# A change to a kernel

A Trainium2 kernel in raw Bass. Each change is traced through the code before it is run; then its result is given, and at the end why.

## The inputs

From the reference program:

~~~python
kernel_name = 'mk_seq_postln_d2_jaxref_r8_15b184'
~~~

The reference program's inputs, by name, type and shape:

~~~text
L0_attn_x: float32 [4, 1024, 128]
L0_attn_Wqkv: float32 [384, 128]
L0_attn_Wout: float32 [128, 128]
L0_ffn_Wg: float32 [8, 128]
L0_ffn_W1: float32 [8, 256, 128]
L0_ffn_W2: float32 [8, 256, 128]
L0_ffn_W3: float32 [8, 128, 256]
L1_attn_w_qkv: float32 [384, 128]
L1_attn_w_out: float32 [128, 128]
L1_attn_b_out: float32 [128]
L1_ffn_rW1: float32 [128, 256]
L1_ffn_rb1: float32 [256]
L1_ffn_rW2: float32 [256, 4]
L1_ffn_rb2: float32 [4]
L1_ffn_We1: float32 [4, 128, 512]
L1_ffn_be1: float32 [4, 512]
L1_ffn_We2: float32 [4, 512, 128]
L1_ffn_be2: float32 [4, 128]
~~~

## The kernel

This version passes the check below. Parts that the changes do not touch are left out, as marked.

~~~python
from contextlib import ExitStack
import numpy as np
import concourse.bass as bass
from concourse import mybir
ALU = mybir.AluOpType
ACT = mybir.ActivationFunctionType
AXX = mybir.AxisListType.X
F32 = mybir.dt.float32
F32R = mybir.dt.float32r
U32 = mybir.dt.uint32
P = 128
B, T, D, H = 4, 1024, 128, 16
DK = D // H
NTOK = B * T
CH = 512
TPC = CH // P
# ... lines 17 to 24 left out
E1, F1 = 4, 512
NH = E0 * F0 // P
# ... lines 27 to 37 left out
HB = 4
LATE = (0, 2)
HALVES = 3 * DK
SUMS = H * CH // P
class Causal:
# ... lines 43 to 93 left out
    def order_of(self, n):
        out = []
        for k in range(2):
            for bk, (_, parts) in enumerate(self.slots[n]):
                for qc, kt, j, off, w in parts[k:k + 1]:
                    out.append((bk, j, kt, (qc + 1) * CH - w, w, off))
# ... lines 100 to 113 left out
        self.S = len(self.steps)
# ... lines 115 to 152 left out
class Chain:
    def __init__(self, eng, sem):
        self.eng, self.sem, self.base, self.n = eng, sem, 0, 0
    def at(self, base):
        self.base, self.n = base, 0
    def link(self, ins, apart=None):
        self.n += 1
        ins.then_inc(self.sem, 1)
        self.eng.wait_ge(self.sem, self.base + self.n)
        if apart is not None:
            self.eng.sem_inc(apart, 1)
def build_program(nc, d, out):
    with ExitStack() as ctx:
        def sb(name, shape, dt=F32):
            return ctx.enter_context(nc.sbuf_tensor(name, shape, dt))
        def sem(name):
            return ctx.enter_context(nc.semaphore(name))
        with ExitStack() as overlay:
            bank = [overlay.enter_context(nc.psum_tensor(f"bank{i}", [P, CH], F32)) for i in range(4)]
            pair = [overlay.enter_context(nc.psum_tensor(f"hid_pair{i}", [P, 2, CH], F32)) for i in range(2)]
            hbank = [pair[0][:, 0, :], pair[0][:, 1, :], pair[1][:, 0, :], pair[1][:, 1, :]]
# ... lines 174 to 185 left out
        w_o = [sb(f"w_o{n}", [P, D]) for n in range(2)]
        b_o1 = sb("b_o1", [P, D])
# ... lines 188 to 191 left out
        rw2 = sb("rw2", [P, 2, E1])
        rb2 = sb("rb2", [P, E1])
        be1 = sb("be1", [P, NH])
        be2 = sb("be2", [P, E1])
        x_tm = sb("x_tm", [P, NT, D])
        v_all = sb("v_all", [P, NT, D])
        o_sb = [sb(f"o_sb{h}", [P, CH]) for h in range(CPB)]
        o_raw = sb("o_raw", [P, CH])
        o_rcp = sb("o_rcp", [P, CH])
        s_raw = sb("s_raw", [P, SUMS])
        s_rcp = sb("s_rcp", [P, SUMS])
        xt = [sb(f"xt{i}", [P, CH]) for i in range(2)]
        xt2 = xt[1]
# ... lines 205 to 208 left out
        with ExitStack() as overlay:
            rh = overlay.enter_context(nc.sbuf_tensor("rh", [P, 2, CH], F32))
            hid_lo = [overlay.enter_context(nc.sbuf_tensor(f"hid_lo{i}", [P, CH], F32R)) for i in range(HB)]
            y_tmp = overlay.enter_context(nc.sbuf_tensor("y_tmp", [P, CH], F32))
# ... lines 213 to 217 left out
        rstd = sb("rstd", [P, 2, TPC])
        mhalf = sb("mhalf", [P, TPC])
        euler = sb("euler", [P, TPC * E1])
# ... lines 221 to 225 left out
        e_sm = sb("e_sm", [P, TPC, E1])
# ... lines 227 to 233 left out
        with ExitStack() as overlay:
            def osb(name, shape, dt=F32):
                return overlay.enter_context(nc.sbuf_tensor(name, shape, dt))
            beside_front = osb("beside_front", [P, 8, CH])
            v_st = [osb(f"v_st{p}", [P, KT, HG, SLOT]) for p in range(2)]
            negmax_h = osb("negmax_h", [P, CPB, 2, HG, TPC])
            negmax = osb("negmax", [P, CPB, HG, TPC])
            negmax2 = osb("negmax2", [P, CPB, 2, HG * TPC])
            negmax_t = osb("negmax_t", [P, CPB, SLOT])
# ... lines 243 to 246 left out
        with ExitStack() as overlay:
            x_hi = [osb(f"x_hi{i}", [P, CH], F32R) for i in range(2)]
            x_lo = [osb(f"x_lo{i}", [P, CH], F32R) for i in range(2)]
            ot = osb("ot", [P, CH])
            res = [osb("res0", [P, TPC, D])]
            xs = [osb("xs0", [P, TPC, D])]
            gate_rows = osb("gate_rows", [E0, CH])
            act_s = [osb(f"act_s{i}", [P, CH]) for i in range(2)]
            with ExitStack() as layer_only:
                hid_hi = [layer_only.enter_context(nc.sbuf_tensor(f"hid_hi{i}", [P, CH], F32R)) for i in range(HB)]
            lin_u = [osb(f"lin_u{i}", [P, CH]) for i in range(2)]
            hid = [osb(f"hid{i}", [P, CH]) for i in range(2)]
            gate_all = [osb("gate_all0", [P, 2, CH])]
            y_sb = osb("y_sb", [P, CH])
            res.append(osb("res1", [P, TPC, D]))
            xs.append(osb("xs1", [P, TPC, D]))
            x_out = osb("x_out", [P, TPC, D])
            gate_all += [osb(f"gate_all{k}", [P, 2, CH]) for k in range(1, E0 // 2)]
        q_scr0 = nc.dram_tensor("q_scr0", [B, P, 2, T], F32, kind="Internal").ap()
        k_scr0 = nc.dram_tensor("k_scr0", [B, H, 2, DK, T], F32, kind="Internal").ap()
        q_scr1 = nc.dram_tensor("q_scr1", [B, H, HALVES, T], F32, kind="Internal").ap()
        k_scr1 = nc.dram_tensor("k_scr1", [B, H, HALVES, T], F32, kind="Internal").ap()
        o_scr = [nc.dram_tensor(f"o_scr{n}", [B, G, P, T], F32, kind="Internal").ap() for n in range(2)]
        rcp_scr = [nc.dram_tensor(f"rcp_scr{n}", [2, P, SUMS], F32, kind="Internal").ap() for n in range(2)]
        gate_scr = nc.dram_tensor("gate_scr", [2, E0, CH], F32, kind="Internal").ap()
        aug_scr = nc.dram_tensor("aug_scr", [2, CPB, P, SLOT], F32, kind="Internal").ap()
# ... lines 273 to 287 left out
        class Stage:
            def __init__(self, n):
                self.x_turned = sem(f"st{n}_x_turned")
                self.xt_ready = sem(f"st{n}_xt_ready")
# ... lines 292 to 302 left out
                self.norm = sem(f"st{n}_norm")
                self.o_loaded = sem(f"st{n}_o_loaded")
# ... lines 305 to 307 left out
                self.ot_ready = sem(f"st{n}_ot_ready")
                self.o_proj = sem(f"st{n}_o_proj")
# ... lines 310 to 316 left out
                self.gate_in = [sem(f"st{n}_gate_in{k}") for k in range((E0, E1)[n - 1] // 2)]
                self.h_ready = sem(f"st{n}_h_ready")
                self.x_upper = sem(f"st{n}_x_upper")
# ... lines 320 to 322 left out
                self.y_done = sem(f"st{n}_y_done")
                self.y_saved = sem(f"st{n}_y_saved")
                self.y_turned = sem(f"st{n}_y_turned")
                self.stats = sem(f"st{n}_stats")
                self.rstd = sem(f"st{n}_rstd")
                self.stats2 = sem(f"st{n}_stats2")
# ... lines 329 to 332 left out
                self.pool_chain = sem(f"st{n}_pool_chain")
# ... lines 334 to 337 left out
                    self.rot_sum = sem("st1_rot_sum")
                    self.qk_ready = sem("st1_qk_ready")
                    self.v_ready = sem("st1_v_ready")
                    self.xt2_turned = sem("st1_xt2_turned")
                    self.xt2_ready = sem("st1_xt2_ready")
                else:
                    self.rh_ready = sem("st2_rh_ready")
# ... lines 345 to 351 stand in the diff
        CONSTS = [(bound, "bound"), (iota8, "iota8"), (w_o[0], "w_o0"), (w_o[1], "w_o1")]
        WEIGHTS = [(w_qkv1, "w_qkv1"), (wg, "wg"), (w3, "w3"), (rw1, "rw1"), (rb1, "rb1"), (rw2, "rw2"),
                   (be1, "be1"), (be2, "be2")]
        ALL_CONSTS = 16 * len(CONSTS)
        ALL_W = 16 * (len(WEIGHTS) + 2)
        x_tiles = d["x"].rearrange("(t p) c -> p t c", p=P)
# ... lines 358 to 416 left out
        def dve_clip(dve, L, i, n):
            dve.wait_ge(L.exp_done, L.N * i + n + 1)
            for kind, bk, many in L.clips[n]:
# ... lines 420 to 431 left out
                if edge is not None:
# ... lines 433 to 459 left out
        def dve_causal(dve, L):
# ... lines 461 to 464 left out
            dve_rcp(dve, stages[1], 0)
# ... lines 466 to 475 left out
        def pool_causal(pool, L):
            pool.wait_ge(stages[0].v_saved, 2 + CPB)
# ... lines 478 to 510 left out
        def sp_load_o(sp, st, L, f, b, hh):
# ... lines 512 to 514 left out
            if not isinstance(f, int) or f > 0:
                sp.wait_ge(st.ot_ready, f)
# ... lines 517 to 519 left out
            sp.dma_start(o_raw[:, :], heads_of(L, b, hh)[:, 0:DK, :]).then_inc(st.o_loaded, 16)
            rows = kept.rearrange("(h x) n -> h (x n)", h=H)
            sp.dma_start(o_rcp[:, :], rows[:, None, :].broadcast_to([H, DK, CH])).then_inc(st.o_loaded, 16)
        def sp_causal(sp, L):
# ... lines 524 to 537 left out
            for i in range(4, NG - 2):
                next_round(i, i % 2)
                if i == 5:
                    for t, name in WEIGHTS:
                        sp.dma_start(t[tuple(slice(None) for _ in t.shape)], d[name]).then_inc(w_loaded, 16)
                    sp.dma_start(b_o1[:, :], d["b_o1"].broadcast_to([P, D])).then_inc(w_loaded, 16)
                    sp.dma_start(rb2[:, :], d["rb2"].broadcast_to([P, E1])).then_inc(w_loaded, 16)
# ... lines 545 to 640 left out
        def act_save_o(act, L, i, qc, s):
# ... lines 642 to 644 left out
            nc.scalar.activation(o_sb[qc][:, :], full_o[:, :], ACT.Copy).then_inc(L.o_saved, 1)
        def act_full_round(act, L, i, nxt):
            for s, (qc, kt, q0, w, last_step) in enumerate(L.steps):
# ... lines 648 to 654 left out
                if not nxt and s == RH_AT:
                    act_beside(act, stages[2], plan[1].hidden, None, 0, 0, 1)
# ... lines 657 to 708 left out
        def dve_full(dve, L):
# ... lines 710 to 719 left out
            dve_rcp(dve, stages[2], 0)
            dve_full_round(dve, L, NG - 1, False)
        def pool_fill_values(pool, L):
            pool.wait_ge(stages[1].y_done, 2 * B * SPC)
# ... lines 724 to 728 left out
        def pool_full(pool, L):
            pool.wait_ge(stages[1].v_saved, CPB)
# ... lines 731 to 761 left out
        def sp_full(sp, L):
# ... lines 763 to 777 left out
            sp_load_sums(sp, stages[2], L, 0, 0, 0)
            sp_keep_o(sp, L, NG - 2, 1)
            sp_load_o(sp, stages[2], L, 0, 0, 0)
            sp_load_aug(sp, L, NG - 1, 1, 1)
            sp_load_sums(sp, stages[2], L, 1, 0, 1)
            sp_keep_o(sp, L, NG - 1, 0)
            sp_keep_o(sp, L, NG - 1, 1)
        def pe_turn_tiles(dst, src):
            for t in range(TPC):
                last = nc.tensor.transpose(dst[:, t * P:(t + 1) * P], src[:, t, :], ident[:, :])
            return last
        def pe_qkv(st, w, x, par):
            for a in range(2):
                nc.tensor.matmul(hbank[2 * par + a], w[:, a, :], x[:, :], start=True, stop=True)
            for t in range(TPC):
                last = nc.tensor.matmul(bank[par][:, t * P:(t + 1) * P], x[:, t * P:(t + 1) * P], w[:, 2, :],
# ... lines 794 to 808 left out
            for a in range(2):
                for t, half in enumerate((qk_hi, qk_lo)):
                    n = slice(hh * CH, (hh + 1) * CH)
                    dst = q_scr0[b, :, t, n] if a == 0 else k_scr0[b, :, t, :, n]
                    sp.dma_start(dst, half[2 * hh + a][:, :]).then_inc(st.pair_stored[hh], 16)
        PAIR = 4 * 16
        class Beside:
# ... lines 816 to 826 stand in the diff
        n_exp = [E0, E1]
        h_banks, h_lead = [2, 4], [1, 3]
        y_bank = [bank[0][:, :], bank[1][:, :]]
        def wait_used(eng, signal, count):
            if not isinstance(count, int) or count > 0:
                eng.wait_ge(signal, count)
        def slice_of(n):
            return slice(n * P, (n + 1) * P)
        def pe_hidden(pe, st, c, par, n, layer):
            pe.wait_ge(st.s_done, c * SPC + n + 1)
            if n == 0:
                pe.wait_ge(st.x_lower, c + 1)
            if layer == 0:
                pe.wait_ge(st.u_done, c * SPC + n + 1)
            for k in range(2 if layer == 0 else 1):
                for a, (w, x) in enumerate(((w_hi[k], x_hi[par]), (w_lo[k], x_hi[par]), (w_hi[k], x_lo[par]))):
                    last = nc.tensor.matmul(hbank[2 * k + n % h_banks[layer]], w[:, slice_of(n)], x[:, :], start=(a == 0),
                                            stop=(a == 2))
            last.then_inc(st.h_ready, 1)
        def front_banks(layer, front):
# ... lines 847 to 852 stand in the diff
                if n == pl.y_turn:
                    pe.wait_ge(st.y_saved, back + 2)
                    if layer == 1:
                        pe.wait_ge(st.gate_t, min(back + 2, 2 * B))
                    for t in range(TPC):
                        last = nc.tensor.transpose(bank[3][:, slice_of(t)], y_sb[:, slice_of(t)], ident[:, :])
                    last.then_inc(st.y_turned, 1)
                if n == pl.x2_turn:
                    pe.wait_ge(st.norm2, back + 1)
                    if front is not None:
                        pe.wait_ge(st.gate_pre, front + 1)
                    pe_turn_tiles(bank[2], x_out).then_inc(st.xt2_turned, 1)
                for k, at in enumerate((pl.q, pl.k)):
                    if n == at:
                        pe.wait_ge(st.xt2_ready, back + 1)
                        if k == 1:
                            pe.wait_ge(st.rot_done, 2 * back + 1)
                        for a in range(2):
                            last = nc.tensor.matmul(bank[2 + a][:, :], w_qkv1[:, 2 * k + a, :], xt2[:, :],
                                                    start=True, stop=True)
                        last.then_inc(st.qk_ready, 1)
                if n == pl.v:
                    pe.wait_ge(st.rot_done, 2 * back + 2)
                    for t in range(TPC):
                        last = nc.tensor.matmul(bank[2][:, slice_of(t)], xt2[:, slice_of(t)], w_qkv1[:, 4, :],
                                                start=True, stop=True)
                    last.then_inc(st.v_ready, 1)
            if front is not None:
                lo, hi = front_banks(layer, front)
                if n == pl.o_proj:
                    pe.wait_ge(st.ot_ready, front + 1)
                    if layer == 0 and back is not None:
                        wait_used(pe, st.v_saved, back)
                    for t in range(TPC):
                        last = nc.tensor.matmul(lo[:, slice_of(t)], ot[:, slice_of(t)], w_o[layer][:, :],
                                                start=True, stop=True)
# ... lines 889 to 898 stand in the diff
                    last.then_inc(st.router_h, 1)
                if n == pl.router:
                    if layer == 0:
                        pe.wait_ge(st.xt_ready, front + 1)
                        for t in range(TPC):
                            last = nc.tensor.matmul(lo[:, t * 8:t * 8 + 8], xt[0][:, slice_of(t)], wg[:, :],
                                                    start=True, stop=True)
                    else:
                        pe.wait_ge(st.rh_ready, front + 1)
                        for t in range(TPC):
                            for f in range(2):
                                last = nc.tensor.matmul(lo[:, t * E1:(t + 1) * E1], rh[:, f, slice_of(t)],
# ... lines 911 to 914 left out
        def pe_turn_gates(pe, st, f):
            pe.wait_ge(st.gates, f + 1)
            for t in range(TPC):
                last = nc.tensor.transpose(bank[3][0:E0, slice_of(t)], gts[:, 0, t, :], ident[:, :])
            last.then_inc(st.gates_turned, 1)
        def pe_product(pe, st, c, n):
            pe.wait_ge(st.hid_ready, c * SPC + n + 1)
            nc.tensor.matmul(bank[0][:, :], w3[:, n, :], hid[n % 2][:, :], start=(n == 0),
                             stop=(n == SPC - 1)).then_inc(st.y_done, 1)
        def pe_split_product(pe, st, c, n):
            per = SPC // E1
            e, f = n // per, n % per
            if f == 0:
                wait_used(pe, st.y_used, c * E1 + e - 1)
            pe.wait_ge(st.hid_ready, c * SPC + n + 1)
            hi, lo = hid_hi[n % HB], hid_lo[n % HB]
            for a, (w, x) in enumerate(((w_hi[1], hi), (w_lo[1], hi), (w_hi[1], lo))):
                last = nc.tensor.matmul(y_bank[e % 2], w[:, slice_of(n)], x[:, :], start=(f == 0 and a == 0),
                                        stop=(f == per - 1 and a == 2))
            last.then_inc(st.y_done, 1)
        def pe_chunk(pe, st, c, par, back, front, layer):
            for n in range(SPC):
                pe_beside(pe, st, n, back, front, 1 - par, layer)
                if layer == 1 and n == GATES_AT:
                    pe_turn_gates(pe, st, c)
                lead = n + h_lead[layer]
                if lead < SPC:
                    pe_hidden(pe, st, c, par, lead, layer)
                elif front is not None:
                    pe_hidden(pe, st, front, 1 - par, lead - SPC, layer)
                if layer == 0:
                    if n == 0:
                        pe.wait_ge(st.y_saved, c + 1)
# ... lines 948 to 954 left out
        def pe_early_front(pe, L, s):
            st = stages[2]
# ... lines 957 to 960 left out
        def pe_end(pe, st, layer):
            if layer == 0:
                for n in range(SPC):
# ... lines 964 to 968 left out
            for u in range(B - 1):
                pe_chunk(pe, st, 2 * u + 1, 1, 2 * u, 2 * u + 2, layer)
                pe_chunk(pe, st, 2 * u + 2, 0, 2 * u + 1, 2 * u + 3, layer)
            pe_chunk(pe, st, 2 * B - 1, 1, 2 * B - 2, None, layer)
            for n in range(SPC):
                pe_beside(pe, st, n, 2 * B - 1, None, 0, layer)
                if layer == 0:
                    pe_pair_beside_back(pe, layers[1], n)
        def act_beside(act, st, n, back, front, par, layer):
            pl = plan[layer]
            if back is not None:
                if n == pl.x2_turn:
                    act.wait_ge(st.xt2_turned, back + 1)
                    nc.scalar.activation(xt2[:, :], bank[2][:, :], ACT.Copy).then_inc(st.xt2_ready, 1)
                if layer == 0 and n in (pl.k, pl.v):
                    a = 0 if n == pl.k else 1
                    act.wait_ge(st.rot_sum, 2 * back + a + 1)
                    act.wait_ge(st.done, back + 1)
                    nc.scalar.activation(qk_hi[a][:, :].bitcast(F32R), rot[2 * a][:, :],
                                         ACT.Copy).then_inc(st.halves_hi, 1)
# ... lines 989 to 996 stand in the diff
                        last = nc.scalar.activation(rh[:, f, :], front_banks(layer, front)[f], ACT.Gelu, bias=rb1[:, f:f + 1])
                    last.then_inc(st.rh_ready, 1)
                if layer == 0 and n == pl.router + 1:
                    act.wait_ge(st.gate_pre, front + 1)
                    nc.scalar.activation(p12[:, 1, :], lead[:, :], ACT.Exp).then_inc(st.gate_exp, 1)
                if n == pl.g_turn:
                    act_save_gates(act, st, front)
        def act_save_gates(act, st, f):
            act.wait_ge(st.gates_turned, f + 1)
            wait_used(act, st.gates_kept, 16 * f)
            nc.scalar.activation(gate_rows[:, :], bank[3][0:E0, :], ACT.Copy).then_inc(st.gate_t, 1)
        def act_aside(act, st, c, n, back, front, par, layer):
            act_beside(act, st, n, back, front, par, layer)
        def act_chunk(act, st, c, par, back, front, layer):
            for n in range(SPC):
                act.wait_ge(st.h_ready, c * SPC + n + 1)
                wait_used(act, st.hid_ready, c * SPC + n - 1)
# ... lines 1014 to 1025 stand in the diff
                    act_aside(act, st, c, m, back, front, 1 - par, layer)
                elif not isinstance(c, int) or c > 0:
                    act_aside(act, st, c - 1, m + SPC, None, c, par, layer)
            if layer == 0:
                act.wait_ge(st.y_done, (c + 1) * SPC)
                nc.scalar.activation(y_sb[:, :], bank[0][:, :], ACT.Copy).then_inc(st.y_saved, 1)
        def act_end(act, st, layer):
            for n in range(SPC) if layer == 0 else ():
                act_beside(act, st, n, None, 0, 0, layer)
                if n == plan[layer].o_turn:
                    for k in range(2):
                        act.wait_ge(raw_loaded[k], 16 * (layer + 1))
                        nc.scalar.activation(w_hi[k][:, :], w_raw[k][:, :], ACT.Copy).then_inc(w_upper, 1)
            act_chunk(act, st, 0, 0, None, 1, layer)
            for u in range(B - 1):
                act_chunk(act, st, 2 * u + 1, 1, 2 * u, 2 * u + 2, layer)
                act_chunk(act, st, 2 * u + 2, 0, 2 * u + 1, 2 * u + 3, layer)
            act_chunk(act, st, 2 * B - 1, 1, 2 * B - 2, None, layer)
            for n in range(SPC - LATE[layer], SPC):
                act_aside(act, st, 2 * B - 1, n, None, None, 0, layer)
            for n in range(SPC):
                act_beside(act, st, n, 2 * B - 1, None, 0, layer)
        def dve_stats(c_, x, k, signal):
            for t in range(TPC):
                ins = nc.vector.bn_stats(st6[:, k, t, :], x[:, t, :])
            c_.link(ins, apart)
# ... lines 1052 to 1054 left out
        def dve_normalise(x, o, k):
            for t in range(TPC):
                ins = nc.vector.tensor_scalar(o[:, t, :], x[:, t, :], mv[:, k, t, 0:1], rstd[:, k, t:t + 1],
                                              ALU.subtract, ALU.mult)
            return ins
        def dve_top2(dve, ch, st, c, layer):
            dve.wait_ge(st.router_in, c + 1)
            if layer == 0:
                ch.link(nc.vector.tensor_copy(sc8[:, :, :], bank[2][:, 0:TPC * 8].rearrange("p (t e) -> p t e", e=8)),
# ... lines 1064 to 1066 left out
            else:
                lg = front_banks(1, c)[0][:, 0:TPC * E1].rearrange("p (t e) -> p t e", e=E1)
                ch.link(nc.vector.tensor_tensor(sc8[:, :, 0:E1], lg, rb2[:, None, :].broadcast_to([P, TPC, E1]), ALU.add))
                ch.link(nc.vector.tensor_reduce(lead[:, :], sc8[:, :, 0:E1], AXX, ALU.max))
                nc.vector.tensor_tensor(sc8[:, :, 0:E1], sc8[:, :, 0:E1],
                                        lead[:, :, None].broadcast_to([P, TPC, E1]),
                                        ALU.subtract).then_inc(st.gate_pre, 1)
        def dve_best(ch):
            for t in range(TPC):
                ins = nc.vector.max(mx8[:, t, :], sc8[:, t, :])
            ch.link(ins, apart)
            for t in range(TPC):
                ins = nc.vector.max_index(ix8[:, t, :], mx8[:, t, :], sc8[:, t, :])
            ch.link(ins)
            ch.link(nc.vector.tensor_copy(ixf[:, :, :], ix8[:, :, :]))
        def dve_weights(dve, ch, st, c, layer):
            dve.wait_ge(st.gate_exp, c + 1)
            if layer == 0:
                ch.link(nc.vector.tensor_scalar(p12[:, 0, :], p12[:, 1, :], 1.0, None, ALU.add))
                ch.link(nc.vector.reciprocal(p12[:, 0, :], p12[:, 0, :]))
                ch.link(nc.vector.tensor_tensor(p12[:, 1, :], p12[:, 1, :], p12[:, 0, :], ALU.mult))
            else:
                ch.link(nc.vector.tensor_reduce(lead[:, :], e_sm[:, :, :], AXX, ALU.add))
                ch.link(nc.vector.reciprocal(lead[:, :], lead[:, :]))
                ch.link(nc.vector.tensor_tensor(sc8[:, :, 0:E1], e_sm[:, :, :],
                                                lead[:, :, None].broadcast_to([P, TPC, E1]), ALU.mult), apart)
                dve_best(ch)
                ch.link(nc.vector.tensor_copy(p12[:, :, :], mx8[:, :, 0:2].rearrange("p t k -> p k t")))
        def dve_spread(ch, st):
            ch.link(nc.vector.tensor_tensor(
# ... lines 1097 to 1099 left out
            ch.link(nc.vector.tensor_tensor(gts[:, :, :, :], gts[:, :, :, :],
                                            p12[:, :, :, None].broadcast_to([P, 2, TPC, E0]), ALU.mult))
            nc.vector.tensor_tensor(gts[:, 0, :, :], gts[:, 0, :, :], gts[:, 1, :, :], ALU.add).then_inc(st.gates, 1)
        def dve_beside(dve, st, n, back, front, par, layer):
            pl = plan[layer]
            fc, bc = dve_front[0], dve_back[0]
            if back is not None:
                if n == pl.y_turn:
                    bc.at(back * BACK_LINKS)
                    dve.wait_ge(st.y_turned, back + 1)
                    bc.link(nc.vector.tensor_tensor(res[1][:, :, :], xs[par][:, :, :],
                                                    bank[3][:, :].rearrange("p (t c) -> p t c", c=D), ALU.add))
                    dve_stats(bc, res[1], 1, st.stats2)
                    assert bc.n == BACK_LINKS
                if n == pl.norm2:
                    dve.wait_ge(st.rstd2, back + 1)
                    if layer == 1:
                        dve.wait_ge(st.done, back + 1)
                    dve.sem_inc(apart, 1)
                    dve_normalise(res[1], x_out, 1).then_inc(st.norm2, 1)
                    if layer == 0:
                        dve.wait_ge(st.norm2, back + 1)
                        dve.sem_inc(apart, 1)
                        nc.vector.tensor_copy(x_tm[:, bass.ds(back * TPC, TPC), :],
                                              x_out[:, :, :]).then_inc(st.x_kept, 1)
                for a, at in enumerate((pl.q, pl.k)):
                    if n == at:
                        dve.wait_ge(st.qk_ready, 2 * back + a + 1)
                        half = slice(par * CH, (par + 1) * CH)
                        nc.vector.tensor_tensor(rot[2 * a][:, :], bank[2][:, :], rope_a[:, half], ALU.mult)
                        nc.vector.tensor_tensor(rot[2 * a + 1][:, :], bank[3][:, :], rope_b[:, half],
                                                ALU.mult).then_inc(st.rot_done, 1)
                if n == pl.v:
                    dve.wait_ge(st.v_ready, back + 1)
                    dve.sem_inc(apart, 1)
                    nc.vector.tensor_copy(v_all[:, bass.ds(back * TPC, TPC), :],
                                          bank[2][:, :].rearrange("p (t c) -> p t c", c=D)).then_inc(st.v_saved, 1)
                    for a in range(2):
                        dve.wait_ge(st.halves_hi, 2 * back + a + 1)
                        nc.vector.tensor_tensor(qk_lo[a][:, :].bitcast(F32R), rot[2 * a][:, :], qk_hi[a][:, :],
# ... lines 1140 to 1147 stand in the diff
                    fc.at(front * FRONT_LINKS[layer] + layer)
                    dve.wait_ge(st.o_proj, front + 1)
                    dve.sem_inc(apart, 1)
                    fc.link(nc.vector.tensor_tensor(res[0][:, :, :], x_tm[:, bass.ds(front * TPC, TPC), :],
                                                    front_banks(layer, front)[0].rearrange("p (t c) -> p t c", c=D),
                                                    ALU.add))
                    if layer == 1:
                        fc.link(nc.vector.tensor_tensor(res[0][:, :, :], res[0][:, :, :],
                                                        b_o1[:, None, :].broadcast_to([P, TPC, D]), ALU.add))
                    dve_stats(fc, res[0], 0, st.stats)
                if n == pl.norm:
                    dve.wait_ge(st.rstd, front + 1)
                    dve_normalise(res[0], xs[par], 0).then_inc(st.norm, 1)
# ... lines 1161 to 1168 stand in the diff
                if n == pl.router:
                    dve_top2(dve, fc, st, front, layer)
                if n == pl.weigh:
                    dve_weights(dve, fc, st, front, layer)
                if n == pl.weigh + layer:
                    dve_spread(fc, st)
                    assert fc.n == FRONT_LINKS[layer], fc.n
        BACK_LINKS = 2
        FRONT_LINKS = [11, 14]
        dve_front, dve_back = [None], [None]
        def dve_weigh(dve, st, c, e):
            dve.wait_ge(st.gate_in[e // 2], 16 * (c + 1))
            dve.wait_ge(st.y_done, c * SPC + (e + 1) * (SPC // E1))
            if e == 0:
                wait_used(dve, st.y_turned, c)
            elif e > 1:
# ... lines 1185 to 1194 stand in the diff
                e = n // per
                if layer == 0:
                    if e % 2 == 0 and n % per == 0:
                        dve.wait_ge(st.gate_in[e // 2], 16 * (c + 1))
                    wait_used(dve, st.y_done, c * SPC + n - 1)
                    dve.wait_ge(st.h_ready, c * SPC + n + 1)
                    nc.vector.tensor_tensor(lin_u[n % 2][:, :], hbank[2 + n % 2], gate_all[e // 2][:, e % 2, :],
                                            ALU.mult).then_inc(st.u_done, 1)
                    dve.wait_ge(st.u_done, NS + c * SPC + n + 1)
                    dve.wait_ge(st.s_done, h_banks[layer] + c * SPC + n + 1)
                    nc.vector.tensor_tensor(hid[n % 2][:, :], act_s[n % 2][:, :], lin_u[n % 2][:, :],
                                            ALU.mult).then_inc(st.hid_ready, 1)
# ... lines 1207 to 1218 stand in the diff
                    dve_beside(dve, st, m, back, front, 1 - par, layer)
                elif not isinstance(c, int) or c > 0:
                    dve_beside(dve, st, m + SPC, None, c, par, layer)
        def dve_end(dve, st, layer):
            dve_front[0], dve_back[0] = Chain(dve, st.chain), Chain(dve, st.back_chain)
            if layer == 1:
                dve_front[0].link(nc.vector.memset(sc8[:, :, E1:8], -1.0))
            for n in range(SPC):
# ... lines 1227 to 1231 left out
                if n == plan[layer].norm:
# ... lines 1233 to 1241 left out
            for u in range(B - 1):
                dve_chunk(dve, st, 2 * u + 1, 1, 2 * u, 2 * u + 2, layer)
                dve_chunk(dve, st, 2 * u + 2, 0, 2 * u + 1, 2 * u + 3, layer)
            dve_chunk(dve, st, 2 * B - 1, 1, 2 * B - 2, None, layer)
            if layer == 1:
                dve_weigh(dve, st, 2 * B - 1, E1 - 1)
            if layer == 0:
                dve.wait_ge(st.hid_ready, 2 * B * SPC)
            for n in range(SPC):
                dve_beside(dve, st, n, 2 * B - 1, None, 1, layer)
                if layer == 0:
                    dve_pair_beside_back(dve, layers[1], n)
        def pool_rstd(pool, pc, wait, sig, k, val):
            pool.wait_ge(wait, val)
            pool.sem_inc(apart_pool, 1)
            pc.link(nc.gpsimd.tensor_scalar(rstd[:, k, :], mv[:, k, :, 1], EPS, None, ALU.add))
            nc.gpsimd.tensor_tensor(rstd[:, k, :], rstd[:, k, :], mhalf[:, :], ALU.pow).then_inc(sig, 1)
        def pool_back(pool, pc, st, c, layer):
            pool_rstd(pool, pc, st.stats2, st.rstd2, 1, c + 1)
            if layer == 0:
                for a in range(2):
                    pool.wait_ge(st.rot_done, 2 * c + a + 1)
                    nc.gpsimd.tensor_tensor(rot[2 * a][:, :], rot[2 * a][:, :], rot[2 * a + 1][:, :],
                                            ALU.add).then_inc(st.rot_sum, 1)
        def pool_gate_exp(pool, st, f):
# ... lines 1267 to 1288 stand in the diff
                tiles = slice(c * TPC, (c + 1) * TPC)
                sp.dma_start(x_tm[:, tiles, :], x_tiles[:, tiles, :]).then_inc(st.x_in[x_group[c]], 16)
            st = stages[0]
            for t, name in FIRST:
                sp.dma_start(t[tuple(slice(None) for _ in t.shape)], d[name]).then_inc(first_loaded, 16)
            for c in range(2 * B):
                load_x(c)
            for t, name in CONSTS:
                sp.dma_start(t[tuple(slice(None) for _ in t.shape)], d[name]).then_inc(const_loaded, 16)
            for b in range(B):
# ... lines 1299 to 1307 left out
            for hh in range(2):
                sp.wait_ge(st.pair_stored[hh], PAIR * (B + 1))
            sp_causal(sp, layers[0])
            st = stages[1]
# ... lines 1312 to 1315 left out
            def load_gates(st, c, pairs):
                for k in pairs:
                    if c > 0 and st is stages[1]:
                        sp.wait_ge(st.u_done, NS + (c - 1) * SPC + (k + 1) * (SPC // (E0 // 2)))
                    elif c > 0:
                        sp.wait_ge(st.y_used, (c - 1) * E1 + 2 * (k + 1))
# ... lines 1322 to 1329 left out
            LAST = 2 * B - 1
# ... lines 1331 to 1333 left out
            for c in range(-1, 2 * B):
# ... lines 1335 to 1350 left out
            st = stages[2]
# ... lines 1352 to 1359 left out
            load_gates(st, 0, range(E1 // 2))
            for c in range(-1, 2 * B):
# ... lines 1362 to 1368 left out
                    sp_load_sums(sp, st, layers[1], c + 4, f // 2, f % 2)
                if c + 2 <= LAST:
                    keep_gates(st, c + 2)
                    load_gates(st, c + 2, range(E1 // 2))
        @block.gpsimd
        def _(pool):
# ... lines 1375 to 1383 stand in the diff
            with act.Fori(0, B) as u:
                for par in range(2):
                    c = 2 * u + par
                    act.wait_ge(st.x_turned, c + 1)
                    nc.scalar.activation(xt[par][:, :], bank[3 - par][:, :], ACT.Copy).then_inc(st.xt_ready, 1)
                    act.wait_ge(st.qkv_ready, c + 1)
                    act.wait_ge(st.pair_stored[par], PAIR * (u + 1))
                    for a in range(2):
                        nc.scalar.activation(qk_hi[2 * par + a][:, :].bitcast(F32R), hbank[2 * par + a],
                                             ACT.Copy).then_inc(st.halves_hi, 1)
            act_causal(act, layers[0])
            act.wait_ge(w_loaded, ALL_W)
            act_end(act, stages[1], 0)
            act_full(act, layers[1])
            act_end(act, stages[2], 1)
        @block.vector
        def _(dve):
            dve.sem_inc(layers[1].pv_done, NP)
            for layer, st in enumerate(stages[1:]):
                dve.sem_inc(st.s_done, h_banks[layer])
                dve.sem_inc(st.y_saved, 1)
                dve.sem_inc(st.done, 1)
            dve.sem_inc(stages[1].u_done, NS)
            for par in range(2):
                dve.sem_inc(stages[0].pair_stored[par], PAIR)
            dve.sem_inc(stages[0].v_saved, 2)
            dve_fill_values(dve, layers[0])
            st = stages[0]
            with dve.Fori(0, B) as u:
                for par in range(2):
                    c = 2 * u + par
                    dve.wait_ge(st.qkv_ready, c + 1)
                    for a in range(2):
                        dve.wait_ge(st.halves_hi, 2 * c + a + 1)
                        nc.vector.tensor_tensor(qk_lo[2 * par + a][:, :].bitcast(F32R), hbank[2 * par + a],
                                                qk_hi[2 * par + a][:, :], ALU.subtract).then_inc(st.halves_lo, 1)
                    nc.vector.tensor_copy(v_all[:, bass.ds(c * TPC, TPC), :],
                                          bank[par][:, :].rearrange("p (t c) -> p t c", c=D)).then_inc(st.v_saved, 1)
# ... lines 1422 to 1424 left out
            dve_end(dve, stages[1], 0)
            dve_full(dve, layers[1])
            dve_end(dve, stages[2], 1)
        @block.tensor
        def _(pe):
            pe.wait_ge(first_loaded, 16 * len(FIRST))
            st = stages[0]
            for u in range(B):
                for par in range(2):
                    c = 2 * u + par
                    pe.wait_ge(st.x_in[x_group[c]], 16 * len(X_GROUPS[x_group[c]]))
                    for t in range(TPC):
                        last = nc.tensor.transpose(bank[3 - par][:, t * P:(t + 1) * P], x_tm[:, c * TPC + t, :],
                                                   ident[:, :])
                    last.then_inc(st.x_turned, 1)
                    pe.wait_ge(st.xt_ready, c + 1)
                    pe.wait_ge(st.v_saved, c + 1)
                    pe_qkv(st, w_qkv0, xt[par], par)
            pe.wait_ge(st.v_saved, 2 * B + 2)
# ... lines 1444 to 1446 left out
            pe_end(pe, stages[1], 0)
            pe_full(pe, layers[1])
            pe_end(pe, stages[2], 1)
_IN_NAMES = ["x", "ident", "bound", "iota8", "w_qkv0", "w_qkv1", "w_o0", "w_o1", "rope_a",
             "rope_b", "b_o1", "wg", "w1", "w2", "w3", "rw1", "rb1", "rw2", "rb2", "we1", "be1", "we2", "be2"]
def _layout(i):
# ... lines 1453 to 1455 left out
    o = {"x": a["L0_attn_x"].reshape(NTOK, D), "ident": np.eye(P, dtype=f)}
    o["bound"] = np.repeat(np.triu(np.full((P, P), np.exp(CLIP), f))[:, None], 2, axis=1)
    o["iota8"] = np.tile(np.arange(E0, dtype=f), (P, 1))
    w = a["L0_attn_Wqkv"].reshape(3, P, D)
    o["w_qkv0"] = c(w.transpose(2, 0, 1))
    w = a["L1_attn_w_qkv"].reshape(3, H, DK // 2, 2, D)
    rows = [np.concatenate([w[s, :, :, t], w[s, :, :, t]], axis=1).reshape(P, D) for s in range(2) for t in range(2)]
    rows.append(a["L1_attn_w_qkv"][2 * P:])
# ... lines 1464 to 1471 left out
    o["b_o1"] = a["L1_attn_b_out"].reshape(1, D)
# ... lines 1473 to 1475 left out
    o["w3"] = c(a["L0_ffn_W3"].transpose(2, 0, 1).reshape(F0 // P, P, E0, D).transpose(1, 2, 0, 3).reshape(P, NH, D))
    o["rw1"] = a["L1_ffn_rW1"]
    o["rb1"] = c(a["L1_ffn_rb1"].reshape(2, P).T)
    o["rw2"] = c(a["L1_ffn_rW2"].reshape(2, P, E1).transpose(1, 0, 2))
    o["rb2"] = a["L1_ffn_rb2"].reshape(1, E1)
    o["we1"] = c(a["L1_ffn_We1"].transpose(1, 0, 2)).reshape(P, NH * P)
    o["be1"] = c(a["L1_ffn_be1"].reshape(NH, P).T)
    o["we2"] = c(a["L1_ffn_We2"].reshape(NH, P, D).transpose(1, 0, 2))
    o["be2"] = c(a["L1_ffn_be2"].T)
    return {k: c(o[k]) for k in _IN_NAMES}
def kernel(**inputs):
# ... lines 1487 to 1491 left out
    out = nc.dram_tensor("out_dram", (NTOK, D), F32, kind="ExternalOutput").ap()
    build_program(nc, aps, out)
    r = _run(nc, [arrays], core_ids=[0])
    return np.asarray(r.results[0]["out_dram"]).reshape(B, T, D)
~~~

## The check

Each version is built for the chip and then run in the instruction-level simulator with its race detector on. The run must end, and the outputs must be finite and agree with the reference within bounds. A version can fail by a data race, a semaphore race, a deadlock, NaN or inf, wrong values, a read of memory that it has not written, or a refusal by the build. The simulator fills memory that was never written with NaN and refuses most reads of bytes that still belong to an earlier tile.

## Change 1, to the kernel above

~~~diff
--- before.py
+++ after.py
@@ -345,7 +345,6 @@
                     self.router_h = sem("st2_router_h")
                     self.y_used = sem("st2_y_used")
                     self.y_sum = sem("st2_y_sum")
-                    self.odd_hi = sem("st2_odd_hi")
         stages = [Stage(n) for n in range(3)]
         block = ctx.enter_context(nc.Block())
         FIRST = [(ident, "ident"), (w_qkv0, "w_qkv0")]
@@ -816,11 +815,11 @@
             pass
         plan = [Beside(), Beside()]
         for pl, steps in ((plan[0], (2, 4, 6, 7, 8, 9, 1, 1, 3, 4, None, 5, 7, 9)),
-                          (plan[1], (4, 6, None, None, None, None, 1, 2, 4, 8, 10, 12, 13, None))):
+                          (plan[1], (5, 7, None, None, None, None, 1, 1, 3, 6, 8, 11, 13, None))):
             (pl.y_turn, pl.norm2, pl.x2_turn, pl.q, pl.k, pl.v,
              pl.o_turn, pl.o_proj, pl.norm, pl.x_turn, pl.hidden, pl.router, pl.weigh, pl.g_turn) = steps
         SPC = NH
-        GATES_AT = 2
+        GATES_AT, WEIGH_AT = 1, 3
         EARLY = (3, 7, 9, 12)
         EARLY_STEPS = {s: [n] for s, n in zip(EARLY, (plan[1].o_proj, plan[1].x_turn, plan[1].hidden, plan[1].router))}
         RH_AT = 10
@@ -847,6 +846,8 @@
             if layer == 1 and front == 0:
                 return hbank[0], hbank[1]
             return bank[2][:, :], bank[3][:, :]
+        def turn_bank(layer, front):
+            return front_banks(layer, front)[1 - layer]
         def pe_beside(pe, st, n, back, front, par, layer):
             pl = plan[layer]
             if back is not None:
@@ -889,10 +890,12 @@
                     last.then_inc(st.o_proj, 1)
                 if n == pl.x_turn:
                     pe.wait_ge(st.norm, front + 1)
-                    pe_turn_tiles(hi, xs[par]).then_inc(st.x_turned, 1)
+                    pe_turn_tiles(turn_bank(layer, front), xs[par]).then_inc(st.x_turned, 1)
                 if n == pl.hidden:
                     pe.wait_ge(st.xt_ready, front + 1)
                     pe.wait_ge(st.x_upper, front + 1)
+                    if back is not None:
+                        pe.wait_ge(st.stats2, back + 1)
                     for f in range(2):
                         last = nc.tensor.matmul((lo, hi)[f], rw1[:, slice_of(f)], xt[0][:, :], start=True,
                                                 stop=True)
@@ -989,8 +992,8 @@
             if front is not None:
                 if n == pl.x_turn and (layer == 0 or front > 0):
                     act.wait_ge(st.x_turned, front + 1)
-                    nc.scalar.activation(xt[0][:, :], bank[3][:, :], ACT.Copy).then_inc(st.xt_ready, 1)
-                    nc.scalar.activation(x_hi[par][:, :], bank[3][:, :], ACT.Copy).then_inc(st.x_upper, 1)
+                    nc.scalar.activation(xt[0][:, :], turn_bank(layer, front), ACT.Copy).then_inc(st.xt_ready, 1)
+                    nc.scalar.activation(x_hi[par][:, :], turn_bank(layer, front), ACT.Copy).then_inc(st.x_upper, 1)
                 if n == pl.hidden:
                     act.wait_ge(st.router_h, front + 1)
                     for f in range(2):
@@ -1014,12 +1017,11 @@
                 if layer == 0:
                     nc.scalar.activation(act_s[n % 2][:, :], hbank[n % 2], ACT.Silu).then_inc(st.s_done, 1)
                 else:
-                    if n % 2 == 0:
-                        wait_used(act, st.y_done, c * SPC + n - HB + 1)
-                        nc.scalar.activation(hid_hi[n % HB][:, :], hbank[n % h_banks[1]], ACT.Gelu, bias=be1[:, n:n + 1])
+                    wait_used(act, st.y_done, c * SPC + n - HB + 1)
+                    nc.scalar.activation(hid_hi[n % HB][:, :], hbank[n % h_banks[1]], ACT.Gelu, bias=be1[:, n:n + 1])
                     nc.scalar.activation(act_s[n % 2][:, :], hbank[n % h_banks[1]], ACT.Gelu,
                                          bias=be1[:, n:n + 1]).then_inc(st.s_done, 1)
-                    if n == GATES_AT + 1:
+                    if n == GATES_AT + 2:
                         act_save_gates(act, st, c)
                 m = n - LATE[layer]
                 if m >= 0:
@@ -1140,8 +1142,9 @@
                                                 ALU.subtract).then_inc(st.halves_lo, 1)
             if front is not None:
                 if n == pl.o_turn - 1:
-                    dve.wait_ge(st.o_loaded, 2 * 16 * (front + 1))
-                    nc.vector.tensor_tensor(ot[:, :], o_raw[:, :], o_rcp[:, :], ALU.mult).then_inc(st.ot_ready, 1)
+                    if layer == 0:
+                        dve.wait_ge(st.o_loaded, 2 * 16 * (front + 1))
+                        nc.vector.tensor_tensor(ot[:, :], o_raw[:, :], o_rcp[:, :], ALU.mult).then_inc(st.ot_ready, 1)
                 if n == (pl.o_turn - 1 if front == 0 else 10):
                     dve_rcp(dve, st, front + 1)
                 if n == pl.o_proj:
@@ -1161,8 +1164,8 @@
                 if n == pl.x_turn:
                     if layer == 1 and front == 0:
                         dve.wait_ge(st.x_turned, 1)
-                        nc.vector.tensor_copy(xt[0][:, :], hbank[1]).then_inc(st.xt_ready, 1)
-                        nc.vector.tensor_copy(x_hi[0][:, :], hbank[1]).then_inc(st.x_upper, 1)
+                        nc.vector.tensor_copy(xt[0][:, :], turn_bank(1, 0)).then_inc(st.xt_ready, 1)
+                        nc.vector.tensor_copy(x_hi[0][:, :], turn_bank(1, 0)).then_inc(st.x_upper, 1)
                     dve.wait_ge(st.x_upper, front + 1)
                     nc.vector.tensor_tensor(x_lo[par][:, :], xt[0][:, :], x_hi[par][:, :].bitcast(F32),
                                             ALU.subtract).then_inc(st.x_lower, 1)
@@ -1185,10 +1188,6 @@
                 dve.wait_ge(st.y_sum, 2 * c + e - 1)
             nc.vector.scalar_tensor_tensor((y_sb if e == 0 else y_tmp)[:, :], y_bank[e % 2], be2[:, e:e + 1],
                                            gate_all[e // 2][:, e % 2, :], ALU.add, ALU.mult).then_inc(st.y_used, 1)
-            if e > 0:
-                dve.wait_ge(st.y_used, c * E1 + e + 1)
-                nc.vector.tensor_tensor(y_sb[:, :], y_sb[:, :], y_tmp[:, :],
-                                        ALU.add).then_inc(st.y_sum if e < E1 - 1 else st.y_saved, 1)
         def dve_chunk(dve, st, c, par, back, front, layer):
             per = SPC // n_exp[layer]
             for n in range(SPC):
@@ -1207,12 +1206,9 @@
                 else:
                     wait_used(dve, st.y_done, c * SPC + n - HB + 1)
                     dve.wait_ge(st.s_done, h_banks[layer] + c * SPC + n + 1)
-                    if n % 2 == 1:
-                        nc.vector.tensor_copy(hid_hi[n % HB][:, :], act_s[n % 2][:, :]).then_inc(st.odd_hi, 1)
-                        dve.wait_ge(st.odd_hi, c * (SPC // 2) + n // 2 + 1)
                     nc.vector.tensor_tensor(hid_lo[n % HB][:, :], act_s[n % 2][:, :], hid_hi[n % HB][:, :].bitcast(F32),
                                             ALU.subtract).then_inc(st.hid_ready, 1)
-                    if n % per == LATE[1] and (n > per or back is not None):
+                    if n % per == WEIGH_AT and (n > per or back is not None):
                         dve_weigh(dve, st, c if n > per else back, (e - 1) % E1)
                 m = n - LATE[layer]
                 if m >= 0:
@@ -1267,22 +1263,44 @@
             pool.wait_ge(st.gate_pre, f + 1)
             nc.gpsimd.tensor_tensor(e_sm[:, :, :], euler[:, :].rearrange("p (t e) -> p t e", e=E1), sc8[:, :, 0:E1],
                                     ALU.pow).then_inc(st.gate_exp, 1)
-        def pool_front(pool, pc, st, f, layer):
-            pool_rstd(pool, pc, st.stats, st.rstd, 0, f + 1)
-            if layer == 1:
-                pool_gate_exp(pool, st, f)
-        def pool_end(pool, st, layer):
+        def pool_divide(pool, st, f):
+            pool.wait_ge(st.o_loaded, 2 * 16 * (f + 1))
+            wait_used(pool, st.o_proj, f)
+            nc.gpsimd.tensor_tensor(ot[:, :], o_raw[:, :], o_rcp[:, :], ALU.mult).then_inc(st.ot_ready, 1)
+        def pool_add(pool, st, c, e):
+            pool.wait_ge(st.y_used, c * E1 + e + 1)
+            if e > 1:
+                pool.wait_ge(st.y_sum, 2 * c + e - 1)
+            nc.gpsimd.tensor_tensor(y_sb[:, :], y_sb[:, :], y_tmp[:, :],
+                                    ALU.add).then_inc(st.y_sum if e < E1 - 1 else st.y_saved, 1)
+        def pool_experts0(pool, st):
             pc = Chain(pool, st.pool_chain)
             for f in range(2):
-                pool_front(pool, pc, st, f, layer)
+                pool_rstd(pool, pc, st.stats, st.rstd, 0, f + 1)
             for c in range(2 * B):
                 if c + 2 < 2 * B:
                     pool_rstd(pool, pc, st.stats, st.rstd, 0, c + 3)
-                if layer == 0 and c == 2 * B - 1:
+                if c == 2 * B - 1:
                     pool_fill_values(pool, layers[1])
-                pool_back(pool, pc, st, c, layer)
-                if layer == 1 and c + 2 < 2 * B:
-                    pool_gate_exp(pool, st, c + 2)
+                pool_back(pool, pc, st, c, 0)
+        def pool_experts1(pool, st):
+            pc = Chain(pool, st.pool_chain)
+            pool_divide(pool, st, 0)
+            pool_rstd(pool, pc, st.stats, st.rstd, 0, 1)
+            pool_gate_exp(pool, st, 0)
+            for c in range(2 * B + 1):
+                front = c + 1 < 2 * B
+                if front:
+                    pool_divide(pool, st, c + 1)
+                    pool_rstd(pool, pc, st.stats, st.rstd, 0, c + 2)
+                if c > 0:
+                    pool_add(pool, st, c - 1, E1 - 1)
+                    pool_back(pool, pc, st, c - 1, 1)
+                if c < 2 * B:
+                    pool_add(pool, st, c, 1)
+                    if front:
+                        pool_gate_exp(pool, st, c + 1)
+                    pool_add(pool, st, c, 2)
         @block.sync
         def _(sp):
             def load_x(c):
@@ -1375,9 +1393,9 @@
             nc.gpsimd.memset(mhalf[:, :], -0.5).then_inc(fills, 1)
             nc.gpsimd.memset(euler[:, :], float(np.e)).then_inc(fills, 1)
             pool_causal(pool, layers[0])
-            pool_end(pool, stages[1], 0)
+            pool_experts0(pool, stages[1])
             pool_full(pool, layers[1])
-            pool_end(pool, stages[2], 1)
+            pool_experts1(pool, stages[2])
         @block.scalar
         def _(act):
             st = stages[0]
~~~

### Trace

**Step 1. Hunks in order.**
- `odd_hi` is dropped from stage 2.
- `plan[1]`: y_turn 4→5, norm2 6→7, o_proj 2→1, norm 4→3, x_turn 8→6, hidden 10→8, router 12→11; weigh stays 13. `GATES_AT` becomes 1, and `WEIGH_AT = 3` is new.
- `turn_bank` selects `front_banks[1]` for layer 0 and `[0]` for layer 1: bank[2], or hbank[0] at front 0.
- The PE x_turn writes `turn_bank`; PE hidden gains a wait on `stats2`.
- ACT reads `turn_bank`, writes `hid_hi` at every n, and saves gates at `GATES_AT + 2`.
- DVE: layer 1 loses its `ot` product, the `y_sb += y_tmp` add and the odd copy; its front-0 copy reads `turn_bank`; weighing moves to `WEIGH_AT`.
- Pool gains `pool_divide` and `pool_add`, and `pool_end` is split in two.

**Step 2. hid_hi.** E1·F1/P = 16 steps, so SPC = 16, per = 4. For every n ACT waits `y_done >= c*SPC + n - HB + 1`, so the product that read slot n%4 four steps earlier is over. That product waited for `hid_ready`, so the DVE read of the slot is over too. ACT then writes `hid_hi` and `act_s`; the second carries `s_done`, and ScalarE's queue is strict FIFO, so DVE's `s_done` wait covers both. No printed wait on `odd_hi` remains.

**Step 3. Banks 2 and 3, layer 1.** o_proj writes bank[2]; DVE adds it into `res[0]`. x_turn then writes bank[2] after `st.norm`, which follows that read. Hidden overwrites bank[2] after `xt_ready` and `x_upper`, both from ACT's reads. Its second half goes to bank[3], where y_turn's transpose lies; the new `pe.wait_ge(st.stats2, back + 1)` follows the DVE read. The gates in bank[3] are read by ACT at n = 3, ahead of its own x_turn reads, so `x_upper` covers chunk 0, where there is no back. The next o_proj waits for `ot_ready`, which Pool gives after `pool_gate_exp`, hence after `gate_pre` and the logits read. These close.

**Step 4. y_tmp and y_sb between DVE and Pool.** In chunk c, DVE weighs e = 0 at n = 7, e = 1 at n = 11, e = 2 at n = 15, and e = 3 at n = 3 of chunk c+1. Does e = 1, which has no wait of its own, overwrite `y_tmp` under Pool's add of the former chunk? Before it, e = 0 waits `y_turned >= c`; PE raised that after `y_saved >= c+1`, which counts the initial 1 plus Pool's final adds through chunk c-1. So the old read is over. e = 2 and e = 3 wait `y_sum` 2c+1 and 2c+2, which are exactly Pool's e = 1 and e = 2 adds. Pool's add at e = 1 waits `y_used >= 4c+2`, covering both operands. All operands are SBUF tensors, legal for GpSimd.

**Step 5. Does Pool's order deadlock?** For c = 0: divide 1, rstd 1, add(0,1), gate_exp 1, add(0,2).
- Middle trip c: divide(c+1) needs only loads and an older o_proj. rstd(c+1) needs stats from DVE at n = 3 (LATE is 2, so m = 1).
- add(c-1,3) follows y_used, also from n = 3. PE's y_turn at n = 5 then passes, DVE's y_turn runs at n = 7, and `pool_back` gets stats2.
- add(c,1) follows n = 11; gate_exp(c+1) follows router at n = 13, and DVE wants it at n = 15. add(c,2) follows the weighing at n = 15, which comes before that wait.
- Last trip c = 8: add(7,3) and back 7, fed by the closing `dve_weigh`.

No cycle shows. PE's gates turn at n = 1 needs DVE's spread, which is m = 14, run at n = 0 of the same chunk; that is available. How the last attention round interleaves with `pool_full` lies in left-out lines.

**Step 6. ot.** `wait_used(pool, st.o_proj, f)` guards its rewriting, and SP's `ot_ready` wait guards `o_raw` and `o_rcp`. The front-0 bank hbank[0] takes o_proj, the turn and then hidden, with the same ordering as in step 3.

**Step 7. xs under the new plan.** `xs` has two buffers. DVE calls `dve_beside(dve, st, m, back, front, 1 - par, layer)`. In chunk c, back = c-1 and front = c+1 have one parity, so both use `xs[1 - par]`. Back's y_turn reads it: `res[1] = xs[par] + bank[3]`. Front's norm writes it: `dve_normalise(res[0], xs[par], 0)`. Which comes first?
- Old plan: y_turn 4, norm 4. In one call the `back` block stands above the `front` block, so the read preceded the write.
- Layer 0: y_turn 2, norm 3, still safe.
- New plan: norm 3, y_turn 5. The write is at n = 5, the read at n = 7.

Take c = 1: back 0, front 2, both xs[0]. At m = 3 DVE stores front 2's normalised rows in xs[0]; at m = 5 it adds xs[0] to the expert output of chunk 0. The residual of chunk 0 is gone. The same holds for c = 2 to 6, so chunks 0 to 5 get the residual of chunks 2 to 7. Chunk 7 has front None, so back 6 is right, and back 7 at the end is right.

**Step 8. Could anything restore the order?** Norm waits only for `rstd` front+1; Pool gives that before add(c-1,3), hence before y_turn is possible. The order norm then y_turn is also DVE's program order. No printed line copies `xs`. The following normalisation keeps the wrong data finite.

**Step 9. Is it also a race?** Write and read are both on DVE. No printed semaphore between n = 5 and n = 7 carries norm's completion back to DVE. The Trainium skill warns that a same-engine read-after-write is not made safe by the drain, but that an intervening DVE op removed the stale read; `hid_lo` subtractions lie between. A detector report is therefore possible, not certain.

**Step 10. Weighing.** The bank and Pool handoffs close. The swapped order of norm and y_turn on a shared `xs` buffer is certain on every schedule and puts another chunk's residual into six of eight output chunks. The forecast is finite but wrong output, with a data-race report on that same pair as the lesser possibility.

Verdict before the run: it gives wrong values (chance of passing: 4 in 100).

### Result

The version failed with a data race.

~~~text
RaceCondition: Single-core race (core 0)
READ(xs0) without proper synchronization with prior op WRITE(xs0) which is DVE instruction #1874, but this READ is only synchronized with DVE instructions through #1873.
Prior Instruction I-6494 : DVE TensorScalarPtr wait:S[st2_rstd]>=3 out=[dt.float32@xs0_set:[[512, 128], [1, 128]]] in=[dt.float32@res0_set:[[512, 128], [1, 128]], dt.float32@mv_set:[[16, 128], [1, 1]], dt.float32@rstd_set:[[8, 128], [1, 1]]] op0=AluOpType.subtract reverse0=False op1=AluOpType.mult reverse1=False apply_transpose=False is_tensor_scalar_addr=False is_scalar_tensor_tensor=False is_tensor_tensor_scan=False negate_second_output=False 
Current Instruction I-6509 : DVE TensorTensor wait:S[st2_y_turned]>=1 out=[dt.float32@res1_set:[[512, 128], [1, 512]]] in=[dt.float32@xs0_set:[[512, 128], [1, 512]], dt.float32@bank3_set:[[512, 128], [1, 512]]] op=AluOpType.add  update:S[st2_back_chain]++1
~~~

## Trying a fix

Step 7 already found this. The write I-6494, waiting `st2_rstd` >= 3, is front 2's norm into `xs0`; the read I-6509, waiting `st2_y_turned` >= 1, is back 0's residual add. A repair can put that read first. Moving norm to y_turn's step does so, and both still precede x_turn at 6.

~~~diff
--- before.py
+++ after.py
@@ -816,5 +816,5 @@
         plan = [Beside(), Beside()]
         for pl, steps in ((plan[0], (2, 4, 6, 7, 8, 9, 1, 1, 3, 4, None, 5, 7, 9)),
-                          (plan[1], (5, 7, None, None, None, None, 1, 1, 3, 6, 8, 11, 13, None))):
+                          (plan[1], (5, 7, None, None, None, None, 1, 1, 5, 6, 8, 11, 13, None))):
             (pl.y_turn, pl.norm2, pl.x2_turn, pl.q, pl.k, pl.v,
              pl.o_turn, pl.o_proj, pl.norm, pl.x_turn, pl.hidden, pl.router, pl.weigh, pl.g_turn) = steps
~~~

At m = 5 the `back` block reads `xs[par]` before the `front` block overwrites it, as in the old plan with both at 4. The risk is a deadlock: PE's x_turn at n = 6 now waits for DVE's n = 7, which needs hidden block 7 (issued at n = 4), products 0 to 3 and the turn at n = 5. All come earlier. Left-out lines that use `plan[layer].norm` remain a smaller risk, so a pass is likely. Chance of passing: 84 in 100.

The patched version passed the check.

The run confirms that reading `xs` before norm's write removes the report, and no deadlock followed; it was not run on a chip. The patch cures the fault. It gives up norm's lead of three steps over x_turn, now one. That products 0 to 3 come earlier was a guess at left-out lines. Setting y_turn to 3 would give the same order, but was not tested.

## Why change 1 failed

The rule that decides the case is the detector's: a read needs a wait or an explicit drain that covers the earlier write even when both run on one engine. The Trainium skill's VectorE page agrees that queue order alone does not make a same-engine read-after-write safe.

Before change 1 the same call of `dve_beside` held both, and the `back` block with its `bc.link` stands above the `front` block, so the residual was read before its buffer was rewritten.

A chip would be harmed (not run): even with the pair ordered, chunks 0 to 5 would take another chunk's residual.

The trace in hindsight. Step 7 reached the cause with the right chunk, buffer and order, and its count of six bad chunks holds. The slip is in steps 9 and 10. Step 9 itself states that "No printed semaphore between n = 5 and n = 7 carries norm's completion back to DVE", then calls a report "possible, not certain" because other DVE ops lie between. That borrows a measurement on silicon for a checker that asks for a wait or an explicit drain.

Step 10 then ranks wrong values first, though the detector stops at the read, before outputs are compared.

The printed code shows the expected discipline: `dve.wait_ge(st.norm2, back + 1)` stands before DVE copies its own `x_out`, and `Chain.link` waits on DVE's own results. With no such wait, the race report was the result to forecast.

The patched version leaves both parity buffers as they were, which bears out step 7: the order of norm and y_turn was the fault.

To carry over. When step numbers in a software pipeline are reordered, check each buffer chosen by parity for a front write that has moved ahead of a back read. If both sit on one engine and no wait or explicit drain before the read covers that write, expect the race report before wrong values.
